# A change to a kernel

A Trainium2 kernel in Tile for eight cores. Each change is traced through the code before it is run; then its result is given, and at the end why.

## The inputs

From the reference program:

~~~python
kernel_name = 'mk_hybrid_d1_jaxref_r8_85cd35'
~~~

The reference program's inputs, by name, type and shape, before any split over the cores:

~~~text
L0_attn_a_x: bfloat16 [2, 2048, 128]
L0_attn_a_Wqkv: bfloat16 [384, 128]
L0_attn_a_Wproj: bfloat16 [128, 128]
L0_attn_a_bproj: bfloat16 [128]
L0_attn_b_W_pe: bfloat16 [8, 62]
L0_attn_b_b_pe: bfloat16 [62]
L0_attn_b_stt_energy: bfloat16 [1, 16, 1, 31]
L0_attn_b_W_fc: bfloat16 [128, 128]
L0_attn_b_gamma: bfloat16 [128]
L0_attn_b_beta: bfloat16 [128]
L0_ffn_ln_gamma: bfloat16 [128]
L0_ffn_ln_beta: bfloat16 [128]
L0_ffn_router_w: bfloat16 [8, 128]
L0_ffn_w12: bfloat16 [8, 1024, 128]
L0_ffn_w3: bfloat16 [8, 128, 512]
~~~

## The kernel

This version passes the check below. Parts that the changes do not touch are left out, as marked.

~~~python
from contextlib import ExitStack, contextmanager
import concourse.bass as bass
from concourse import mybir
from concourse.masks import make_identity
BF = mybir.dt.bfloat16
F32 = mybir.dt.float32
I32 = mybir.dt.int32
U32 = mybir.dt.uint32
AF = mybir.ActivationFunctionType
ALU = mybir.AluOpType
AX = mybir.AxisListType
ET = mybir.EngineType
ALL = [list(range(8))]
NT = 4
CAP = 1280.0
def input_shard_spec():
    return {
        "L0_attn_a_x": ("core_a", ("core_b", "hbm"), None),
        "L0_ffn_w12": (None, ("core_a", "core_b", "hbm"), None),
        "L0_ffn_w3": (None, ("core_a", "core_b", "hbm"), None),
    }
def kernel(tc, ins, outs):
    nc = tc.nc
    ins = {k: v[:] for k, v in ins.items()}
    V, S, G, T = nc.vector, nc.scalar, nc.gpsimd, nc.tensor
    def flat(ap):
        return ap.rearrange("p a b -> p (a b)")
    @contextmanager
    def after(*engines):
        with ExitStack() as st:
            for e in engines:
                prev = next((i for i in reversed(nc.cur_bb.bb.instructions) if i.engine == e), None)
                if prev is not None:
                    st.enter_context(tc.issue_after(prev))
            yield
    @contextmanager
    def ordered(*engines):
        bb = nc.cur_bb
        last = bb.bb.instructions[-1]
        yield
        assert nc.cur_bb is bb
        traced = bb.bb.instructions
        start = next(k for k in reversed(range(len(traced))) if traced[k] is last) + 1
        prev = {}
        for i in traced[start:]:
            if i.engine in engines:
                if i.engine in prev:
                    tc.add_manual_dep(i, prev[i.engine].name, mybir.DependencyInfo(mybir.DependencyClass.NoSync, mybir.DependencyReason.DATA), reason="ordered")
                prev[i.engine] = i
    STRICT = (ET.PE, ET.DVE, ET.Activation)
    with (
        tc.sbuf_pool(name="const", bufs=1) as cp,
        tc.sbuf_pool(name="work", bufs=2) as wp,
        tc.sbuf_pool(name="one", bufs=1) as op,
        tc.tile_pool(name="dram", bufs=1, space=bass.MemoryType.DRAM) as dp,
    ):
        xb = cp.tile([128, NT, 128], BF, name="xb")
        nc.sync.dma_start(out=xb[:], in_=ins["L0_attn_a_x"].rearrange("o (n p) c -> p (o n) c", p=128))
        wq_raw = cp.tile([128, 3, 128], BF, name="wq_raw")
        nc.scalar.dma_start(out=wq_raw[:], in_=ins["L0_attn_a_Wqkv"].rearrange("(j e) c -> e j c", e=128))
        w12_raw = cp.tile([128, 8, 128], BF, name="w12_raw")
        nc.sync.dma_start(out=w12_raw[:], in_=ins["L0_ffn_w12"].rearrange("e f d -> f e d"))
        w3_raw = cp.tile([128, 512], BF, name="w3_raw")
        nc.scalar.dma_start(out=w3_raw[:], in_=ins["L0_ffn_w3"].rearrange("e d f -> (e d) f"))
        wp_raw = cp.tile([128, 128], BF, name="wp_raw")
        nc.sync.dma_start(out=wp_raw[:], in_=ins["L0_attn_a_Wproj"])
        bproj_row = cp.tile([1, 128], BF, name="bproj_row")
        nc.sync.dma_start(out=bproj_row[:], in_=ins["L0_attn_a_bproj"].unsqueeze(0))
        ident = cp.tile([128, 128], BF, name="ident")
        make_identity(nc, ident[:])
        eps = cp.tile([128, 3], F32, name="eps")
        for i, v in enumerate((1e-5, 1e-10, 1e-6)):
            V.memset(eps[:, i : i + 1], v)
        ones = cp.tile([128, 128], BF, name="ones")
        V.memset(ones[:], 1.0)
        maskh = cp.tile([128, 16], BF, name="maskh")
        G.memset(maskh[:], 1.0)
        G.affine_select(out=maskh[:], in_=maskh[:], pattern=[[-8, 16]], compare_op=ALU.is_ge, fill=0.0, base=0, channel_multiplier=1)
        G.affine_select(out=maskh[:], in_=maskh[:], pattern=[[8, 16]], compare_op=ALU.is_ge, fill=0.0, base=7, channel_multiplier=-1)
        mask8 = cp.tile([128, 16, 8], BF, name="mask8")
        G.tensor_copy(mask8[:], maskh[:].unsqueeze(2).broadcast_to([128, 16, 8]))
        pid = G.partition_id()
        i8 = cp.tile([128, 8], I32, name="i8")
        G.iota(i8[:], pattern=[[1, 8]], base=0, channel_multiplier=0)
        r8 = cp.tile([128, 8], F32, name="r8")
        G.tensor_copy(r8[:], i8[:])
        i84 = cp.tile([128, 2, 4], I32, name="i84")
        G.iota(i84[:], pattern=[[0, 2], [1, 4]], base=0, channel_multiplier=0)
        q8 = cp.tile([128, 8], F32, name="q8")
        G.tensor_copy(q8[:], flat(i84[:]))
        pidf = cp.tile([128, 1], F32, name="pidf")
        G.tensor_copy(pidf[:], r8[:, bass.ds(pid, 1)])
        qf = cp.tile([128, 1], F32, name="qf")
        G.tensor_copy(qf[:], q8[:, bass.ds(pid, 1)])
        b4f = cp.tile([128, 1], F32, name="b4f")
        G.tensor_tensor(b4f[:], pidf[:], qf[:], ALU.subtract)
        b4e = cp.tile([128, 1], F32, name="b4e")
        G.tensor_scalar(b4e[:], b4f[:], 4.0, None, ALU.add)
        ge4 = cp.tile([128, 8], F32, name="ge4")
        G.tensor_scalar(ge4[:], r8[:], b4f[:], None, ALU.is_ge)
        sel_bt = cp.tile([128, 8], F32, name="sel_bt")
        G.tensor_scalar(sel_bt[:], r8[:], b4e[:], None, ALU.is_lt)
        G.tensor_tensor(sel_bt[:], sel_bt[:], ge4[:], ALU.mult)
        def stat_tiles(nm):
            return (
                op.tile([128, NT, 6], F32, name=nm + "st"),
                op.tile([128, NT, 2], F32, name=nm + "mv"),
                op.tile([128, NT], F32, name=nm + "rs"),
            )
        def stat(s, xt, n):
            V.bn_stats(s[0][:, n, :], xt[:, n, :])
            V.bn_aggr(s[1][:, n, :], s[0][:, n, :])
        def rstd(s, mul, which, a=0, b=NT):
            S.activation(s[2][:, a:b], s[1][:, a:b, 1], AF.Abs_reciprocal_sqrt, bias=eps[:, which : which + 1], scale=mul)
        def preload(func, after):
            d = wp.tile([128, 1], F32, name="dummy")
            S.activation(d[:], after, func)
        def norm(out, xt, s, n, eng=None):
            (eng or V).tensor_scalar(out, xt, s[1][:, n, 0:1], s[2][:, n : n + 1], ALU.subtract, ALU.mult)
        def late_consts(c):
            tri = c["tri"] = cp.tile([128, 128], BF, name="tri")
            G.affine_select(out=tri[:], in_=ones[:], pattern=[[1, 128]], compare_op=ALU.is_ge, fill=0.0, base=0, channel_multiplier=-1)
            pm1f = cp.tile([128, 1], F32, name="pm1f")
            G.tensor_scalar(pm1f[:], pidf[:], -1.0, None, ALU.add)
            selp = c["selp"] = cp.tile([128, 2, 8], F32, name="selp")
# ... lines 126 to 129 left out
            base_s = cp.tile([128, 1], F32, name="base_s")
            G.tensor_scalar(base_s[:], qf[:], 512.0, None, ALU.mult)
            iu = cp.tile([128, 5], I32, name="iu")
            G.iota(iu[:], pattern=[[128, 5]], base=-29, channel_multiplier=1)
            cntf = cp.tile([128, 5], F32, name="cntf")
            G.tensor_scalar(cntf[:], iu[:], base_s[:], None, ALU.add)
            posm = cp.tile([128, 1], F32, name="posm")
# ... lines 137 to 139 left out
            c["invc"] = cp.tile([128, 640], F32, name="invc")
            wblk = c["wblk"] = cp.tile([128, 62, 16], BF, name="wblk")
            G.tensor_tensor(wblk[:], wpe_rep[:].unsqueeze(2).broadcast_to([128, 62, 16]), maskh[:].unsqueeze(1).broadcast_to([128, 62, 16]), ALU.mult)
            bpeh = cp.tile([1, 62], BF, name="bpeh")
            G.tensor_copy(bpeh[:, 31:62], bpe_row[:, 31:62])
            G.tensor_scalar(bpeh[:, 0:31], bpe_row[:, 0:31], 0.5, None, ALU.mult)
            brow = c["brow"] = cp.tile([1, 62, 16], BF, name="brow")
            G.tensor_copy(brow[:], bpeh[:].unsqueeze(2).broadcast_to([1, 62, 16]))
            sttk = c["sttk"] = cp.tile([128, 31, 16], BF, name="sttk")
            G.tensor_copy(sttk[:], stt_hk[:].rearrange("p h k -> p k h"))
            CW = c["CW"] = cp.tile([128, 16, 8, 2, 9], BF, name="CW")
            cwo = c["cwo"] = cp.tile([128, 128], BF, name="cwo")
            G.memset(cwo[:], 1.0)
            skew = c["skew"] = dp.tile([NT, 128, 1024], BF, name="skew")
            c["cid"] = cp.tile([128, 544, 2], BF, name="cid")
            G.memset(c["cid"][:, 542:544, :], 0.0)
        def late_consts_dve(c):
            rcn = cp.tile([128, 5], F32, name="rcn")
            V.reciprocal(rcn[:], c["cntf"][:])
            V.tensor_tensor(rcn[:, 0:1], rcn[:, 0:1], c["posm"][:], ALU.mult)
            dg = cp.tile([128, 5, 128], F32, name="dg")
# ... lines 161 to 165 left out
            zer = cp.tile([128, 1024], BF, name="zer")
            G.memset(zer[:], 0.0)
            nc.sync.dma_start(out=c["skew"][:].rearrange("n p c -> p n c"), in_=zer[:].unsqueeze(1).broadcast_to([128, NT, 1024]))
        rep8 = cp.tile([8, 16, 8], BF, name="rep8")
        G.tensor_copy(rep8[:], ident[0:8, 0:8].unsqueeze(1).broadcast_to([8, 16, 8]))
        wf_raw = cp.tile([128, 128], BF, name="wf_raw")
        rt_raw = cp.tile([8, 128], BF, name="rt_raw")
        lngb_b = cp.tile([128, 2], BF, name="lngb_b")
        wpe8 = cp.tile([8, 62], BF, name="wpe8")
        bpe_row = cp.tile([1, 62], BF, name="bpe_row")
        stt_hk = cp.tile([128, 16, 31], BF, name="stt_hk")
        gb_bc = cp.tile([128, 2, 128], BF, name="gb_bc")
# ... lines 178 to 187 left out
        W12 = cp.tile([128, 8, 8, 128], BF, name="W12")
        W3 = cp.tile([128, 8, 4, 128], BF, name="W3")
        kve = op.tile([128, 8, 9], F32, name="kve")
        x1 = op.tile([128, NT, 128], F32, name="x1")
        s1 = stat_tiles("m1")
        C = {}
        identf = cp.tile([128, 128], F32, name="identf")
        lngb = cp.tile([128, 2], F32, name="lngb")
        ebase = cp.tile([128, 4], F32, name="ebase")
        onesf = cp.tile([128, 128], F32, name="onesf")
        tri_s = cp.tile([128, 128], BF, name="tri_s")
        sel_lt = cp.tile([128, 8], F32, name="sel_lt")
        wpe_rep = cp.tile([128, 62], BF, name="wpe_rep")
        wfcT = cp.tile([128, 128], BF, name="wfcT")
        rtT = cp.tile([128, 8], BF, name="rtT")
        par = cp.tile([128, 2], F32, name="par")
        alt = cp.tile([1, 2, 128], BF, name="alt")
        def pool_consts():
            make_identity(nc, identf[:])
            G.tensor_copy(lngb[:], lngb_b[:])
            G.memset(onesf[:], 1.0)
            G.memset(ebase[:], 2.718281828459045)
            G.affine_select(out=tri_s[:], in_=ones[:], pattern=[[1, 128]], compare_op=ALU.is_ge, fill=0.0, base=-1, channel_multiplier=-1)
            G.tensor_scalar(sel_lt[:], r8[:], pidf[:], None, ALU.is_lt)
        with (
            tc.psum_pool(name="ap", bufs=4) as pp,
            tc.psum_pool(name="at", bufs=2) as pt_,
            tc.psum_pool(name="aj", bufs=1) as pj,
        ):
            wqT = cp.tile([128, 3, 128], BF, name="wqT")
            xn = op.tile([128, NT, 128], BF, name="xn")
            xnT = op.tile([128, 512], BF, name="xnT")
            phik = op.tile([128, NT, 128], BF, name="phik")
            vx = op.tile([128, NT, 129], BF, name="vx")
            phiq = op.tile([128, 512], BF, name="phiq")
            w12m = cp.tile([128, 8, 128], BF, name="w12m")
            w3m = cp.tile([128, 4, 128], BF, name="w3m")
            wprojT = cp.tile([128, 128], BF, name="wprojT")
            kvm = op.tile([128, 16, 8], F32, name="kvm")
            kvs = op.tile([128, 9], F32, name="kvs")
            sa = stat_tiles("a")
            def phi_act(ps):
                e = wp.tile([128, 512], BF, name="phie", bufs=3)[:, 0 : ps.shape[1]]
                S.activation(e, ps, AF.Exp)
                return e
            def phi_dve(out, ps, e):
                V.tensor_scalar(e, e, 1.0, None, ALU.min)
                V.scalar_tensor_tensor(out, ps, 0.0, e, ALU.max, ALU.add)
            with ordered(*STRICT):
                preload(AF.Abs_reciprocal_sqrt, eps[:, 0:1])
                pt = pt_.tile([128, 1024], BF, name="pt", tag="t")
# ... lines 239 to 248 left out
                ptx = [pt_.tile([128, 1024], BF, name=f"ptx{i}", tag="t") for i in range(2)]
# ... lines 250 to 252 left out
                V.tensor_copy(xnT[:, 0:256], ptx[0][:, 0:256])
                S.copy(xnT[:, 256:512], ptx[1][:, 0:256])
                kps = [pp.tile([128, 2, 128], F32, name=f"kps{i}", tag="p") for i in range(2)]
                for n in range(NT):
                    T.matmul(kps[n // 2][:, n % 2, :], xnT[:, 128 * n : 128 * n + 128], wqT[:, 1, :], start=True, stop=True)
                vps = pp.tile([128, 512], F32, name="vps", tag="p")
                for n in range(NT):
                    T.matmul(vps[:, 128 * n : 128 * n + 128], xnT[:, 128 * n : 128 * n + 128], wqT[:, 2, :], start=True, stop=True)
                ek = [phi_act(flat(kps[i][:])) for i in range(2)]
                S.copy(vx[:, :, 0:128], vps[:].rearrange("p (n c) -> p n c", n=NT))
                for i in range(2):
                    phi_dve(phik[:, 2 * i : 2 * i + 2, :].rearrange("p n c -> p (n c)"), flat(kps[i][:]), ek[i])
                pt12 = pt_.tile([128, 1024], BF, name="pt12", tag="t")
                for e in range(8):
                    T.transpose(pt12[:, 128 * e : 128 * e + 128], w12_raw[:, e, :], ident[:])
                S.copy(flat(w12m[:]), pt12[:])
                qps = pp.tile([128, 512], F32, name="qps", tag="p")
                T.matmul(qps[:], wqT[:, 0, :], xnT[:], start=True, stop=True)
                kvps = pp.tile([128, 129], F32, name="kvps", tag="p")
                for n in range(NT):
                    T.matmul(kvps[:], phik[:, n, :], vx[:, n, :], start=(n == 0), stop=(n == NT - 1))
                V.tensor_tensor(kvm[:], kvps[:, 0:128].rearrange("p (h m) -> p h m", m=8), mask8[:], ALU.mult)
                V.tensor_copy(kvs[:, 8:9], kvps[:, 128:129])
# ... lines 276 to 278 left out
                pt3 = pt_.tile([128, 1024], BF, name="pt3", tag="t")
# ... lines 280 to 285 left out
                prj = [pj.tile([128, 2, 128], F32, name=f"prj{i}", tag=f"prj{i}") for i in range(2)]
# ... lines 287 to 290 left out
                ptw = pt_.tile([128, 1024], BF, name="ptw", tag="t")
# ... lines 292 to 296 left out
                wrp = pp.tile([128, 64], F32, name="wrp", tag="p")
                T.matmul(wrp[:, 0:62], flat(rep8[:]), wpe8[:], start=True, stop=True)
                for i in range(2):
                    T.matmul(wrp[:, 62 + i : 63 + i], alt[:, i, :], ones[0:1, 0:1], start=True, stop=True)
# ... lines 301 to 307 left out
                def send12(i):
                    cc.remote_dma_broadcast_einops(W12[:, :, 2 * i : 2 * i + 2, :], w12m[:, 2 * i : 2 * i + 2, :], remote_sem=s[i], repeat="R p e f -> S p R e f")
# ... lines 310 to 321 left out
            def warm(n):
                jk = pt_.tile([128, 1024], BF, name="jk", tag="t")
                for _ in range(n):
                    T.transpose(jk[:, 0:128], ident[:], ident[:])
            with ordered(*STRICT):
                kvt = op.tile([128, 8, 9], F32, name="kvt")
                V.tensor_tensor(kvt[:], kve[:], sel_bt[:].unsqueeze(2).broadcast_to([128, 8, 9]), ALU.mult)
                kvsum = op.tile([128, 9], F32, name="kvsum")
                V.tensor_reduce(kvsum[:], kvt[:].rearrange("p r f -> p f r"), AX.X, ALU.add)
                KS = op.tile([128, 128], BF, name="KS")
                V.tensor_scalar(KS[:], flat(mask8[:]), kvsum[:, 8:9], None, ALU.mult)
                warm(14)
                KV = op.tile([128, 16, 8], BF, name="KV")
                V.tensor_tensor(KV[:], kvsum[:, 0:8].unsqueeze(1).broadcast_to([128, 16, 8]), mask8[:], ALU.mult)
                attT = op.tile([128, 512], BF, name="attT")
                dn, oo = [], []
                for i in range(2):
                    d_ = pp.tile([128, 256], F32, name=f"dn{i}", tag="p")
                    T.matmul(d_[:], KS[:], phiq[:, 256 * i : 256 * i + 256], start=True, stop=True)
                    dn.append(d_)
                for i in range(2):
                    o_ = pp.tile([128, 256], F32, name=f"oo{i}", tag="p")
                    T.matmul(o_[:], flat(KV[:]), phiq[:, 256 * i : 256 * i + 256], start=True, stop=True)
                    oo.append(o_)
                warm(6)
                for i in range(2):
                    cs_ = slice(256 * i, 256 * i + 256)
                    dq = wp.tile([128, 256], F32, name="dq")
# ... lines 350 to 361 left out
                xh1 = op.tile([128, NT, 128], F32, name="xh")
                def x1_copy():
                    for i in range(2):
                        V.tensor_copy(x1[:, 2 * i : 2 * i + 2, :], prj[i][:])
                for n in range(NT):
                    norm(xh1[:, n, :], prj[n // 2][:, n % 2, :], s1, n)
        def moe(xh, nm, xin, done, hook=None, first=None, act_half=True):
            with (
                tc.psum_pool(name=nm + "m", bufs=2, reuse_waits="tile") as pm,
                tc.psum_pool(name=nm + "g", bufs=3, reuse_waits="tile") as pg,
                tc.psum_pool(name=nm + "u", bufs=3, reuse_waits="tile") as pu,
                ordered(*STRICT),
            ):
                ptf = [pm.tile([128, 256], F32, name=f"ptf{i}", tag="m") for i in range(2)]
                for n in range(NT):
                    T.transpose(ptf[n // 2][:, 128 * (n % 2) : 128 * (n % 2) + 128], xh[:, n, :], identf[:])
                xT = op.tile([128, 512], BF, name="xT")
                xTb = op.tile([128, 512], F32, name="xTb")
                xlo = op.tile([128, 512], BF, name="xlo")
# ... lines 381 to 385 left out
                for i in range(2):
                    G.tensor_scalar(xTb[:, 256 * i : 256 * i + 256], xT[:, 256 * i : 256 * i + 256], lngb[:, 1:2], None, ALU.subtract)
                if first is not None:
                    first()
                hs, ys, finished = {}, {}, []
                gate = op.tile([128, NT, 8], F32, name="gate")
                acc = op.tile([128, NT, 128], F32, name=nm + "acc")
                def ffn1(k):
                    e, c = divmod(k, 4)
                    g = pg.tile([128, 512], F32, name="g", tag="g")
                    T.matmul(g[:], W12[:, c, e, :], xT[:], start=True, stop=True)
                    sg = wp.tile([128, 512], BF, name="sg", bufs=4)
                    S.activation(sg[:], g[:], AF.Silu)
                    u = pu.tile([128, 512], F32, name="u", tag="u")
                    T.matmul(u[:], W12[:, 4 + c, e, :], xT[:], start=True, stop=True)
                    hs[k] = (sg, u)
                def hmul(k):
                    sg, u = hs[k]
                    h = wp.tile([128, 512], BF, name="h", bufs=9)
                    V.tensor_tensor(h[:], sg[:], u[:], ALU.mult)
                    hs[k] = h
                def ffn2(k):
                    e, c = divmod(k, 4)
                    if c == 0:
                        ys[e] = pm.tile([128, NT, 128], F32, name="y", tag="m")
                    y = ys[e]
                    h = hs.pop(k)
                    for n in range(NT):
                        T.matmul(y[:, n, :], h[:, 128 * n : 128 * n + 128], W3[:, :, c, 16 * e : 16 * e + 16], start=(c == 0 and n == 0), stop=(c == 3), skip_group_check=True)
                    if c == 3:
                        finished.append(e)
                yws = {}
                def evacuate(e, i):
                    y = ys[e]
                    if i == 0:
                        yws[e] = wp.tile([128, NT, 128], F32, name="yw")
                    for n in (2 * i, 2 * i + 1):
                        S.activation(yws[e][:, n, :], y[:, n, :], AF.Copy, scale=gate[:, n, e : e + 1])
                    if i == 1:
                        G.tensor_tensor(acc[:], yws[e][:], (xin if e == 0 else acc)[:], ALU.add)
                lg = pm.tile([128, NT, 8], F32, name="lg", tag="m")
                cps = pm.tile([128, NT + 1, 8], F32, name="cps", tag="m")
                lgs = op.tile([128, NT, 8], F32, name="lgs")
                srt = op.tile([128, NT, 8], F32, name="srt")
                sri = op.tile([128, NT, 8], U32, name="sri")
                idx = op.tile([128, NT, 2], F32, name="idx")
                oh = op.tile([128, 2, NT, 8], F32, name="oh")
                mask = op.tile([128, NT, 8], BF, name="mask")
                posl = op.tile([128, NT + 1, 8], F32, name="posl")
                cev = op.tile([128, 8, 8], F32, name=nm + "cev")
                d2 = op.tile([128, NT], F32, name="d2")
                sm = op.tile([128, NT], F32, name="sm")
                p12 = op.tile([128, 2, NT], F32, name="p12")
                gw = op.tile([128, 2, NT, 8], F32, name="gw")
                cm = op.tile([128, 8, 8], F32, name="cm")
                pre = op.tile([128, 8], F32, name="pre")
                kept = op.tile([128, NT, 8], F32, name="kept")
                def r_low():
                    for i in range(2):
                        V.scalar_tensor_tensor(xlo[:, 256 * i : 256 * i + 256], ptf[i][:], lngb[:, 0:1], xTb[:, 256 * i : 256 * i + 256], ALU.mult, ALU.subtract)
                def r_logits():
                    for n in range(NT):
                        T.matmul(lg[:, n, :], xT[:, 128 * n : 128 * n + 128], rtT[:], start=True, stop=False)
                        T.matmul(lg[:, n, :], xlo[:, 128 * n : 128 * n + 128], rtT[:], start=False, stop=True)
                def r_max():
                    V.tensor_scalar(lgs[:], lg[:], -1e4, 1e4, ALU.max, ALU.min)
                    for n in range(NT):
                        V.max(srt[:, n, :], lgs[:, n, :])
                    G.tensor_tensor(d2[:], srt[:, :, 1], srt[:, :, 0], ALU.subtract)
                    G.tensor_tensor(d2[:], ebase[:], d2[:], ALU.pow)
                    G.tensor_scalar(sm[:], d2[:], 1.0, 1e-12, ALU.add, ALU.add)
                def r_index():
                    for n in range(NT):
                        V.max_index(sri[:, n, :], srt[:, n, :], lgs[:, n, :])
                    G.tensor_copy(idx[:], sri[:, :, 0:2])
                def r_onehot():
                    V.tensor_tensor(
                        oh[:].rearrange("p k n e -> p n k e"),
                        r8[:].unsqueeze(1).unsqueeze(1).broadcast_to([128, NT, 2, 8]),
                        idx[:].unsqueeze(3).broadcast_to([128, NT, 2, 8]),
                        ALU.is_equal,
                    )
                    G.tensor_tensor(mask[:], oh[:, 0], oh[:, 1], ALU.add)
                def r_count():
                    V.reciprocal(p12[:, 0], sm[:])
                    for n in range(NT):
                        T.matmul(cps[:, NT, :], ones[:], mask[:, n, :], start=(n == 0), stop=(n == NT - 1))
                    for n in range(NT):
                        for m in range(n):
                            T.matmul(cps[:, n, :], ones[:], mask[:, m, :], start=(m == 0), stop=False)
                        T.matmul(cps[:, n, :], tri_s[:], mask[:, n, :], start=(n == 0), stop=True)
                def r_exchange():
                    V.tensor_copy(posl[:], cps[:])
                    with tc.collective(replica_groups=ALL, shared_outs=[cev[:]], sems=1) as cc:
                        (rsem,) = cc.sems
                        cc.remote_dma_broadcast_einops(cev[:], posl[:, NT, :], remote_sem=rsem, repeat="R p f -> S p R f")
                        with after(ET.Pool):
                            G.tensor_tensor(p12[:, 1], d2[:], p12[:, 0], ALU.mult)
                            G.tensor_tensor(gw[:], oh[:], p12[:].unsqueeze(3).broadcast_to([128, 2, NT, 8]), ALU.mult)
                            G.tensor_tensor(gate[:], gw[:, 0], gw[:, 1], ALU.add)
                        cc.wait_inc(rsem, 16, acquire=[cev[:]])
                def r_prefix():
                    G.tensor_tensor(cm[:], cev[:], sel_lt[:].unsqueeze(2).broadcast_to([128, 8, 8]), ALU.mult)
                    V.tensor_reduce(pre[:], cm[:].rearrange("p r e -> p e r"), AX.X, ALU.add)
                    V.tensor_scalar(pre[:], pre[:], -1.0, CAP - 0.5, ALU.mult, ALU.add)
                def r_kept():
                    V.tensor_tensor(kept[:], posl[:, 0:NT, :], pre[:].unsqueeze(1).broadcast_to([128, NT, 8]), ALU.is_lt)
                    G.tensor_tensor(gate[:], gate[:], kept[:], ALU.mult)
                steps = {1: [r_low], 2: [r_logits], 3: [r_max], 4: [r_index], 5: [r_onehot], 6: [r_count], 7: [r_exchange], 10: [r_prefix], 11: [r_kept]}
                todo, k2 = [], 0
                for k in range(32 + 3):
                    if k < 32:
                        ffn1(k)
                    for f in steps.get(k, []):
# ... lines 500 to 502 left out
                    if k >= 13:
                        todo += [(e, i) for e in finished if e < 6 for i in range(2)]
                        for e in finished:
                            if e == 6:
                                for n in range(NT):
                                    V.scalar_tensor_tensor(acc[:, n, :], ys[6][:, n, :], gate[:, n, 6:7], acc[:, n, :], ALU.mult, ALU.add)
                        finished.clear()
                        if todo:
                            evacuate(*todo.pop(0))
                    lag = 6 if k < 16 else max(3, 6 - (k - 12) // 4)
                    while k2 <= min(31, k - lag):
                        ffn2(k2)
                        k2 += 1
                    if k == 14 and hook is not None:
                        with after(ET.Pool, ET.SP):
                            hook()
                done(ys[7], acc, gate)
        x2 = op.tile([128, NT, 128], F32, name="x2")
        sb = stat_tiles("b")
        def done1(y, acc, gate):
            preload(AF.Abs_reciprocal_sqrt, eps[:, 0:1])
            def add(n):
                V.scalar_tensor_tensor(x2[:, n, :], y[:, n, :], gate[:, n, 7:8], acc[:, n, :], ALU.mult, ALU.add)
            def bn(n):
                V.bn_stats(sb[0][:, n, :], x2[:, n, :])
            def ag(n):
                V.bn_aggr(sb[1][:, n, :], sb[0][:, n, :])
            for f, n in ((add, 0), (add, 1), (bn, 0), (add, 2), (bn, 1), (ag, 0), (add, 3), (ag, 1), (bn, 2), (bn, 3), (ag, 2), (ag, 3)):
                f(n)
                if f is ag and n % 2:
                    rstd(sb, 1.0, 0, n - 1, n + 1)
        moe(xh1, "m1", x1, done1, lambda: late_consts_dve(C), x1_copy)
        x3 = op.tile([128, NT, 128], F32, name="x3")
        s2 = stat_tiles("m2")
        tri, selp, invc, wblk, brow, sttk, _, CW, skew, cid = (C[k] for k in ("tri", "selp", "invc", "wblk", "brow", "sttk", "par", "CW", "skew", "cid"))
        xh2 = op.tile([128, NT, 128], F32, name="xh2")
        dg = C["dg"]
        with (
            tc.psum_pool(name="bg", bufs=2, reuse_waits="tile") as pg,
            tc.psum_pool(name="bu", bufs=2, reuse_waits="tile") as pu,
            tc.psum_pool(name="bt", bufs=2, reuse_waits="tile") as pt_,
            tc.psum_pool(name="bm", bufs=2, reuse_waits="tile") as pm,
            ordered(*STRICT),
        ):
            for h_ in range(2):
                ips = pm.tile([128, 512], F32, name="ips", tag="m")
# ... lines 549 to 552 left out
            ybh = op.tile([128, NT, 128], BF, name="ybh")
            ybl = op.tile([128, NT, 128], BF, name="ybl")
            yb = op.tile([128, NT, 128], F32, name="yb")
            x2b = op.tile([128, NT, 128], F32, name="x2b")
            cs = pm.tile([128, 512], F32, name="cs", tag="m")
# ... lines 558 to 561 left out
            tail = op.tile([128, 30], F32, name="tail")
            V.tensor_copy(tail[:], cs[:, 482:512])
            te = op.tile([128, 8, 30], F32, name="te")
# ... lines 565 to 571 left out
            def bias_mm(n):
                gp = pg.tile([128, 496], F32, name="gp", tag="g")
                dps = pu.tile([128, 496], F32, name="dps", tag="u")
                T.matmul(gp[:], ones[0:1, :], brow[:, 31:62, :].rearrange("p k h -> p (k h)"), start=True, stop=False)
                T.matmul(dps[:], ones[0:1, :], brow[:, 0:31, :].rearrange("p k h -> p (k h)"), start=True, stop=False)
                gps.append(gp)
                dpss.append(dps)
            bias_mm(0)
            bias_mm(1)
            jp = op.tile([128, 2, 8], F32, name="jp")
            pre2 = op.tile([128, 2], F32, name="pre2")
            ciT = op.tile([128, 512], BF, name="ciT")
            cih = op.tile([128, 30], BF, name="cih")
# ... lines 585 to 592 left out
            def windows_pe(hb):
                pw = pt_.tile([128, 8, 128], BF, name="pw", tag="t")
                for b in range(8):
                    w0 = 64 * (8 * hb + b)
                    T.transpose(pw[:, b, :], cidf[:, w0 : w0 + 128], ident[:])
                return pw
            def windows_act(hb, pw):
                pwv = pw[:].rearrange("p b (i q d) -> p b i q d", i=2, q=8)
                for i in range(2):
                    S.activation(CW[:, 8 * hb : 8 * hb + 8, :, i, 0:8], pwv[:, :, i], AF.Copy, scale=par[:, i : i + 1])
            cv = op.tile([128, NT, 128], BF, name="cv")
            cvT = op.tile([128, 512], BF, name="cvT")
            vg = op.tile([128, NT, 128], F32, name="vg")
            sc = stat_tiles("c")
            Bts = []
            def energy_mm(n):
                gp, dps = gps[n], dpss[n]
                lhs = ciT[:, 128 * n : 128 * n + 128]
                T.matmul(gp[:], lhs, wblk[:, 31:62, :].rearrange("p k h -> p (k h)"), start=False, stop=True)
                T.matmul(dps[:], lhs, wblk[:, 0:31, :].rearrange("p k h -> p (k h)"), start=False, stop=True)
            def e_tanh(n):
                ths[n] = wp.tile([128, 496], BF, name="th")
                S.activation(ths[n][:], gps[n][:], AF.Tanh, scale=0.5)
            def e_mul(n):
                ens[n] = wp.tile([128, 31, 16], BF, name="en", bufs=3)
                V.scalar_tensor_tensor(ens[n][:].rearrange("p k h -> p (k h)"), ths[n][:], 1.0, dpss[n][:], ALU.add, ALU.mult)
            def e_add(n, eng):
                eng.tensor_tensor(ens[n][:], ens[n][:], sttk[:], ALU.add)
            mxs = {}
            def e_max(n):
                mxs[n] = wp.tile([128, 16], BF, name="mx")
                V.tensor_reduce(mxs[n][:], ens[n][:].rearrange("p k h -> p h k"), AX.X, ALU.max)
            def e_sub(n):
                V.tensor_tensor(ens[n][:], ens[n][:], mxs[n][:].unsqueeze(1).broadcast_to([128, 31, 16]), ALU.subtract)
            def e_exp(n):
                we = wp.tile([128, 31, 16], BF, name="we")
                S.activation(we[:].rearrange("p k h -> p (k h)"), ens[n][:].rearrange("p k h -> p (k h)"), AF.Exp)
                sk = skew[n]
                dst = bass.AP(sk.tensor, sk.offset, [[32 * 1024, 4], [1040, 32], [1, 496]])
                nc.sync.dma_start(out=dst, in_=we[:].rearrange("p k h -> p (k h)"))
                Bt = wp.tile([128, 1024], BF, name="Bt", bufs=4)
                nc.sync.dma_start(out=Bt[:], in_=skew[n])
                Bts.append(Bt)
# ... lines 636 to 643 left out
            e_mul(0)
            e_add(0, V)
            e_max(0)
            e_mul(1)
            e_add(1, G)
            e_sub(0)
            e_exp(0)
            e_tanh(2)
# ... lines 652 to 654 left out
            e_mul(2)
            e_add(2, G)
            e_max(1)
            e_sub(1)
            e_exp(1)
            e_tanh(3)
# ... lines 661 to 663 left out
            e_add(3, V)
            e_max(2)
# ... lines 666 to 677 left out
            for n in range(NT):
                fc = (pg if n % 2 == 0 else pu).tile([128, 128], F32, name="fc", tag="g" if n % 2 == 0 else "u")
                T.matmul(fc[:], ident[:], ybh[:, n, :], start=True, stop=False)
                T.matmul(fc[:], ident[:], ybl[:, n, :], start=False, stop=False)
                fcs.append(fc)
            ats, pos = {}, {}
            def c_trans(n):
                pa = pt_.tile([128, 8, 128], BF, name="pa", tag="t")
                Bv = Bts[n][:].rearrange("p (j q) -> p q j", q=8)
                for q in range(8):
                    T.transpose(pa[:, q, :], Bv[:, q, :], ident[:])
                ats[n] = wp.tile([128, 8, 128], BF, name="at")
                S.copy(ats[n][:], pa[:])
            def c_conv(n):
                at = ats[n]
                pos[n] = po = pm.tile([128, 8, 2, 9], F32, name="po", tag="m")
                for q in range(8):
                    for b in range(4):
                        T.matmul(po[32 * b : 32 * b + 32, q].rearrange("p i m -> p (i m)"), at[:, q, 32 * b : 32 * b + 32], CW[:, 4 * n + b, q].rearrange("p i m -> p (i m)"), start=True, stop=True, tile_position=(0, 32 * b))
            def c_norm(n):
                po = pos[n]
                rc = wp.tile([128, 8, 2], F32, name="rc")
                V.reciprocal(rc[:], po[:, :, :, 8])
                V.tensor_tensor(cv[:, n, :].rearrange("p (i q d) -> p q i d", i=2, q=8), po[:, :, :, 0:8], rc[:].unsqueeze(3).broadcast_to([128, 8, 2, 8]), ALU.mult)
            def c_fc(n):
                ptc = pt_.tile([128, 1024], BF, name="ptc", tag="t")
                T.transpose(ptc[:, 0:128], cv[:, n, :], ident[:])
                S.copy(cvT[:, 128 * n : 128 * n + 128], ptc[:, 0:128])
                T.matmul(fcs[n][:], cvT[:, 128 * n : 128 * n + 128], wfcT[:], start=False, stop=True)
            def c_stat(n):
                V.bn_stats(sc[0][:, n, :], fcs[n][:])
                V.bn_aggr(sc[1][:, n, :], sc[0][:, n, :])
                rstd(sc, 1.0, 2, n, n + 1)
                V.scalar_tensor_tensor(vg[:, n, :], fcs[n][:], sc[1][:, n, 0:1], gb_bc[:, 0, :], ALU.subtract, ALU.mult)
            def c_x3(n):
                V.scalar_tensor_tensor(x3[:, n, :], vg[:, n, :], sc[2][:, n : n + 1], x2b[:, n, :], ALU.mult, ALU.add)
                stat(s2, x3, n)
                rstd(s2, 1.0 + 1e-5, 1, n, n + 1)
            def c_xh(n):
                norm(xh2[:, n, :], x3[:, n, :], s2, n)
            c_trans(0)
            c_trans(1)
            c_conv(0)
            c_norm(0)
            c_trans(2)
            c_conv(1)
            c_fc(0)
            c_norm(1)
            c_stat(0)
            c_trans(3)
            c_conv(2)
            c_fc(1)
            c_norm(2)
            c_x3(0)
            c_stat(1)
            c_conv(3)
            c_fc(2)
            c_norm(3)
            c_xh(0)
            c_x3(1)
            c_stat(2)
            c_fc(3)
            c_xh(1)
            c_x3(2)
            c_stat(3)
            c_xh(2)
            c_x3(3)
            c_xh(3)
            preload(AF.Silu, s2[2][:, 3:4])
        ob = op.tile([128, NT, 128], BF, name="ob")
        def done2(y, acc, gate):
            for n in range(NT):
                V.scalar_tensor_tensor(ob[:, n, :], y[:, n, :], gate[:, n, 7:8], acc[:, n, :], ALU.mult, ALU.add)
        moe(xh2, "m2", x3, done2, act_half=False)
        oall = op.tile([128, 8, NT, 128], BF, name="oall")
# ... lines 753 to 756 left out
        of = outs[0][:].rearrange("b (r n p) c -> p (b r) n c", r=4, n=NT)
# ... lines 758 to 760 left out
~~~

## The check

Each version is built for the chip and then run in the instruction-level simulator with its race detector on. The run must end, and the outputs must be finite and agree with the reference within bounds. A version can fail by a data race, a semaphore race, a deadlock, NaN or inf, wrong values, a read of memory that it has not written, or a refusal by the build. The simulator fills memory that was never written with NaN and refuses most reads of bytes that still belong to an earlier tile. Tile gives a tile its slot at its first write; tiles of one tag take their slots in the order in which the code first writes them, while other ready work may be reordered; a deadlock over slots is found when the kernel is built.

## Change 1, to the kernel above

~~~diff
--- before.py
+++ after.py
@@ -210,9 +210,11 @@
             G.affine_select(out=tri_s[:], in_=ones[:], pattern=[[1, 128]], compare_op=ALU.is_ge, fill=0.0, base=-1, channel_multiplier=-1)
             G.tensor_scalar(sel_lt[:], r8[:], pidf[:], None, ALU.is_lt)
         with (
-            tc.psum_pool(name="ap", bufs=4) as pp,
+            tc.psum_pool(name="ap", bufs=2) as pp0,
+            tc.psum_pool(name="aj", bufs=1) as pj0,
+            tc.psum_pool(name="aq", bufs=2) as pp1,
+            tc.psum_pool(name="ak", bufs=1) as pj1,
             tc.psum_pool(name="at", bufs=2) as pt_,
-            tc.psum_pool(name="aj", bufs=1) as pj,
         ):
             wqT = cp.tile([128, 3, 128], BF, name="wqT")
             xn = op.tile([128, NT, 128], BF, name="xn")
@@ -252,10 +254,10 @@
                     T.transpose(ptx[n // 2][:, 128 * (n % 2) : 128 * (n % 2) + 128], xn[:, n, :], ident[:])
                 V.tensor_copy(xnT[:, 0:256], ptx[0][:, 0:256])
                 S.copy(xnT[:, 256:512], ptx[1][:, 0:256])
-                kps = [pp.tile([128, 2, 128], F32, name=f"kps{i}", tag="p") for i in range(2)]
+                kps = [p_.tile([128, 2, 128], F32, name=f"kps{i}", tag="p") for i, p_ in enumerate((pp0, pp1))]
                 for n in range(NT):
                     T.matmul(kps[n // 2][:, n % 2, :], xnT[:, 128 * n : 128 * n + 128], wqT[:, 1, :], start=True, stop=True)
-                vps = pp.tile([128, 512], F32, name="vps", tag="p")
+                vps = pp0.tile([128, 512], F32, name="vps", tag="p")
                 for n in range(NT):
                     T.matmul(vps[:, 128 * n : 128 * n + 128], xnT[:, 128 * n : 128 * n + 128], wqT[:, 2, :], start=True, stop=True)
                 ek = [phi_act(flat(kps[i][:])) for i in range(2)]
@@ -266,9 +268,9 @@
                 for e in range(8):
                     T.transpose(pt12[:, 128 * e : 128 * e + 128], w12_raw[:, e, :], ident[:])
                 S.copy(flat(w12m[:]), pt12[:])
-                qps = pp.tile([128, 512], F32, name="qps", tag="p")
+                qps = pp1.tile([128, 512], F32, name="qps", tag="p")
                 T.matmul(qps[:], wqT[:, 0, :], xnT[:], start=True, stop=True)
-                kvps = pp.tile([128, 129], F32, name="kvps", tag="p")
+                kvps = pp0.tile([128, 129], F32, name="kvps", tag="p")
                 for n in range(NT):
                     T.matmul(kvps[:], phik[:, n, :], vx[:, n, :], start=(n == 0), stop=(n == NT - 1))
                 V.tensor_tensor(kvm[:], kvps[:, 0:128].rearrange("p (h m) -> p h m", m=8), mask8[:], ALU.mult)
@@ -283,7 +285,7 @@
                 S.copy(flat(w3m[:]), pt3[:, 0:512])
                 S.copy(wprojT[:], pt3[:, 512:640])
                 preload(AF.Abs_reciprocal_sqrt, eps[:, 0:1])
-                prj = [pj.tile([128, 2, 128], F32, name=f"prj{i}", tag=f"prj{i}") for i in range(2)]
+                prj = [p_.tile([128, 2, 128], F32, name=f"prj{i}", tag="prj") for i, p_ in enumerate((pj0, pj1))]
                 for n in range(NT):
                     T.matmul(prj[n // 2][:, n % 2, :], ident[:], xb[:, n, :], start=(n % 2 == 0), stop=False, skip_group_check=True)
                 for n in range(NT):
@@ -294,7 +296,7 @@
                 V.memset(alt[:], 0.0)
                 V.memset(alt[:, 0, 0:128:2], 1.0)
                 V.memset(alt[:, 1, 1:128:2], 1.0)
-                wrp = pp.tile([128, 64], F32, name="wrp", tag="p")
+                wrp = pp1.tile([128, 64], F32, name="wrp", tag="p")
                 T.matmul(wrp[:, 0:62], flat(rep8[:]), wpe8[:], start=True, stop=True)
                 for i in range(2):
                     T.matmul(wrp[:, 62 + i : 63 + i], alt[:, i, :], ones[0:1, 0:1], start=True, stop=True)
@@ -336,11 +338,11 @@
                 attT = op.tile([128, 512], BF, name="attT")
                 dn, oo = [], []
                 for i in range(2):
-                    d_ = pp.tile([128, 256], F32, name=f"dn{i}", tag="p")
+                    d_ = (pp0, pp1)[i].tile([128, 256], F32, name=f"dn{i}", tag="p")
                     T.matmul(d_[:], KS[:], phiq[:, 256 * i : 256 * i + 256], start=True, stop=True)
                     dn.append(d_)
                 for i in range(2):
-                    o_ = pp.tile([128, 256], F32, name=f"oo{i}", tag="p")
+                    o_ = (pp0, pp1)[i].tile([128, 256], F32, name=f"oo{i}", tag="p")
                     T.matmul(o_[:], flat(KV[:]), phiq[:, 256 * i : 256 * i + 256], start=True, stop=True)
                     oo.append(o_)
                 warm(6)
@@ -360,16 +362,15 @@
                 rstd(s1, 1.0 + 1e-5, 1)
                 preload(AF.Silu, s1[2][:, 0:1])
                 xh1 = op.tile([128, NT, 128], F32, name="xh")
-                def x1_copy():
-                    for i in range(2):
-                        V.tensor_copy(x1[:, 2 * i : 2 * i + 2, :], prj[i][:])
+                def x1_copy(i):
+                    S.copy(x1[:, 2 * i : 2 * i + 2, :], prj[i][:])
                 for n in range(NT):
                     norm(xh1[:, n, :], prj[n // 2][:, n % 2, :], s1, n)
         def moe(xh, nm, xin, done, hook=None, first=None, act_half=True):
             with (
-                tc.psum_pool(name=nm + "m", bufs=2, reuse_waits="tile") as pm,
                 tc.psum_pool(name=nm + "g", bufs=3, reuse_waits="tile") as pg,
                 tc.psum_pool(name=nm + "u", bufs=3, reuse_waits="tile") as pu,
+                tc.psum_pool(name=nm + "m", bufs=2, reuse_waits="tile") as pm,
                 ordered(*STRICT),
             ):
                 ptf = [pm.tile([128, 256], F32, name=f"ptf{i}", tag="m") for i in range(2)]
@@ -385,8 +386,6 @@
                     V.tensor_scalar(xT[:, 256:512], ptf[1][:], lngb[:, 0:1], lngb[:, 1:2], ALU.mult, ALU.add)
                 for i in range(2):
                     G.tensor_scalar(xTb[:, 256 * i : 256 * i + 256], xT[:, 256 * i : 256 * i + 256], lngb[:, 1:2], None, ALU.subtract)
-                if first is not None:
-                    first()
                 hs, ys, finished = {}, {}, []
                 gate = op.tile([128, NT, 8], F32, name="gate")
                 acc = op.tile([128, NT, 128], F32, name=nm + "acc")
@@ -492,30 +491,37 @@
                     V.tensor_tensor(kept[:], posl[:, 0:NT, :], pre[:].unsqueeze(1).broadcast_to([128, NT, 8]), ALU.is_lt)
                     G.tensor_tensor(gate[:], gate[:], kept[:], ALU.mult)
                 steps = {1: [r_low], 2: [r_logits], 3: [r_max], 4: [r_index], 5: [r_onehot], 6: [r_count], 7: [r_exchange], 10: [r_prefix], 11: [r_kept]}
-                todo, k2 = [], 0
+                todo, k2, freed = [], 0, {-2: 0, -1: 0}
                 for k in range(32 + 3):
                     if k < 32:
                         ffn1(k)
+                    if k < 2 and first is not None:
+                        first(k)
                     for f in steps.get(k, []):
                         f()
                     if 1 <= k <= 32:
                         hmul(k - 1)
-                    if k >= 13:
+                    if k >= 12:
                         todo += [(e, i) for e in finished if e < 6 for i in range(2)]
-                        for e in finished:
-                            if e == 6:
-                                for n in range(NT):
-                                    V.scalar_tensor_tensor(acc[:, n, :], ys[6][:, n, :], gate[:, n, 6:7], acc[:, n, :], ALU.mult, ALU.add)
-                        finished.clear()
+                        finished[:] = [e for e in finished if e >= 6]
+                        if k >= 32 and 6 in finished:
+                            finished.remove(6)
+                            for n in range(NT):
+                                V.scalar_tensor_tensor(acc[:, n, :], ys[6][:, n, :], gate[:, n, 6:7], acc[:, n, :], ALU.mult, ALU.add)
                         if todo:
-                            evacuate(*todo.pop(0))
-                    lag = 6 if k < 16 else max(3, 6 - (k - 12) // 4)
-                    while k2 <= min(31, k - lag):
+                            e, i = todo.pop(0)
+                            evacuate(e, i)
+                            if i == 1:
+                                freed[e] = k + 1
+                    n2 = 0
+                    while k2 <= min(31, k - 3) and (k2 % 4 or freed.get(k2 // 4 - 2, 99) <= k) and (n2 < 2 or k > 30):
                         ffn2(k2)
                         k2 += 1
+                        n2 += 1
                     if k == 14 and hook is not None:
                         with after(ET.Pool, ET.SP):
                             hook()
+                assert k2 == 32, k2
                 done(ys[7], acc, gate)
         x2 = op.tile([128, NT, 128], F32, name="x2")
         sb = stat_tiles("b")
@@ -641,28 +647,28 @@
             e_tanh(1)
             bias_mm(2)
             energy_mm(2)
+            e_tanh(2)
             e_mul(0)
             e_add(0, V)
             e_max(0)
             e_mul(1)
-            e_add(1, G)
             e_sub(0)
             e_exp(0)
-            e_tanh(2)
+            e_add(1, V)
             pw0 = windows_pe(0)
             bias_mm(3)
             energy_mm(3)
+            e_tanh(3)
+            e_max(1)
             e_mul(2)
             e_add(2, G)
-            e_max(1)
             e_sub(1)
             e_exp(1)
-            e_tanh(3)
             windows_act(0, pw0)
             pw1 = windows_pe(1)
             e_mul(3)
+            e_max(2)
             e_add(3, V)
-            e_max(2)
             e_sub(2)
             e_exp(2)
             e_max(3)
@@ -680,7 +686,8 @@
                 T.matmul(fc[:], ident[:], ybh[:, n, :], start=True, stop=False)
                 T.matmul(fc[:], ident[:], ybl[:, n, :], start=False, stop=False)
                 fcs.append(fc)
-            ats, pos = {}, {}
+            ats, pos, ptcs = {}, {}, {}
+            pair = lambda a: slice(a, a + 2)
             def c_trans(n):
                 pa = pt_.tile([128, 8, 128], BF, name="pa", tag="t")
                 Bv = Bts[n][:].rearrange("p (j q) -> p q j", q=8)
@@ -699,50 +706,60 @@
                 rc = wp.tile([128, 8, 2], F32, name="rc")
                 V.reciprocal(rc[:], po[:, :, :, 8])
                 V.tensor_tensor(cv[:, n, :].rearrange("p (i q d) -> p q i d", i=2, q=8), po[:, :, :, 0:8], rc[:].unsqueeze(3).broadcast_to([128, 8, 2, 8]), ALU.mult)
-            def c_fc(n):
-                ptc = pt_.tile([128, 1024], BF, name="ptc", tag="t")
-                T.transpose(ptc[:, 0:128], cv[:, n, :], ident[:])
-                S.copy(cvT[:, 128 * n : 128 * n + 128], ptc[:, 0:128])
+            def c_ft(n):
+                ptcs[n] = pt_.tile([128, 1024], BF, name="ptc", tag="t")
+                T.transpose(ptcs[n][:, 0:128], cv[:, n, :], ident[:])
+                S.copy(cvT[:, 128 * n : 128 * n + 128], ptcs[n][:, 0:128])
+            def c_fm(n):
                 T.matmul(fcs[n][:], cvT[:, 128 * n : 128 * n + 128], wfcT[:], start=False, stop=True)
-            def c_stat(n):
-                V.bn_stats(sc[0][:, n, :], fcs[n][:])
-                V.bn_aggr(sc[1][:, n, :], sc[0][:, n, :])
-                rstd(sc, 1.0, 2, n, n + 1)
-                V.scalar_tensor_tensor(vg[:, n, :], fcs[n][:], sc[1][:, n, 0:1], gb_bc[:, 0, :], ALU.subtract, ALU.mult)
-            def c_x3(n):
-                V.scalar_tensor_tensor(x3[:, n, :], vg[:, n, :], sc[2][:, n : n + 1], x2b[:, n, :], ALU.mult, ALU.add)
-                stat(s2, x3, n)
-                rstd(s2, 1.0 + 1e-5, 1, n, n + 1)
-            def c_xh(n):
-                norm(xh2[:, n, :], x3[:, n, :], s2, n)
+            def c_stat(a):
+                for n in (a, a + 1):
+                    V.bn_stats(sc[0][:, n, :], fcs[n][:])
+                for n in (a, a + 1):
+                    V.bn_aggr(sc[1][:, n, :], sc[0][:, n, :])
+                rstd(sc, 1.0, 2, a, a + 2)
+            def c_vg(a):
+                for n in (a, a + 1):
+                    V.scalar_tensor_tensor(vg[:, n, :], fcs[n][:], sc[1][:, n, 0:1], gb_bc[:, 0, :], ALU.subtract, ALU.mult)
+            def c_x3(a):
+                for n in (a, a + 1):
+                    V.scalar_tensor_tensor(x3[:, n, :], vg[:, n, :], sc[2][:, n : n + 1], x2b[:, n, :], ALU.mult, ALU.add)
+                for n in (a, a + 1):
+                    V.bn_stats(s2[0][:, n, :], x3[:, n, :])
+                for n in (a, a + 1):
+                    V.bn_aggr(s2[1][:, n, :], s2[0][:, n, :])
+                rstd(s2, 1.0 + 1e-5, 1, a, a + 2)
+            def c_xh(a):
+                for n in (a, a + 1):
+                    norm(xh2[:, n, :], x3[:, n, :], s2, n)
             c_trans(0)
             c_trans(1)
             c_conv(0)
             c_norm(0)
             c_trans(2)
+            c_ft(0)
             c_conv(1)
-            c_fc(0)
             c_norm(1)
+            c_fm(0)
+            c_trans(3)
+            c_ft(1)
+            c_conv(2)
+            c_norm(2)
+            c_fm(1)
             c_stat(0)
-            c_trans(3)
-            c_conv(2)
-            c_fc(1)
-            c_norm(2)
+            c_vg(0)
+            c_conv(3)
+            c_ft(2)
+            c_norm(3)
+            c_fm(2)
+            c_ft(3)
+            c_fm(3)
             c_x3(0)
-            c_stat(1)
-            c_conv(3)
-            c_fc(2)
-            c_norm(3)
+            c_stat(2)
             c_xh(0)
-            c_x3(1)
-            c_stat(2)
-            c_fc(3)
-            c_xh(1)
+            c_vg(2)
             c_x3(2)
-            c_stat(3)
             c_xh(2)
-            c_x3(3)
-            c_xh(3)
             preload(AF.Silu, s2[2][:, 3:4])
         ob = op.tile([128, NT, 128], BF, name="ob")
         def done2(y, acc, gate):
~~~

### Trace

1. Hunks in order.
 - The PSUM pools `ap`(4), `at`(2), `aj`(tags prj0, prj1) become `ap`(2), `aj`(1), `aq`(2), `ak`(1), `at`(2).
 - kps, vps, qps, kvps, prj, wrp, dn and oo are redistributed over pp0/pp1/pj0/pj1.
 - `x1_copy` becomes per-half and moves from VectorE to ScalarE.
 - The moe pools are opened in the order g, u, m; `first(k)` runs after `ffn1(0)` and `ffn1(1)`.
 - The moe loop gets a lag of 3, a `freed` gate, evacuation from k = 12, and the e == 6 add at k >= 32.
 - The energy section reorders tanh, add and max; `e_add(1)` goes from G to V.
 - The conv tail splits `c_fc` into `c_ft`/`c_fm`, and stat, vg, x3 and xh handle pairs.

2. PSUM space. The attention section uses 2+1+2+1+2 = 8 banks, moe 3+3+2 = 8. Every tile is at most one 2 KiB bank: pt is 1024 × 2 B, vps is 512 × 4 B. The eight banks per partition that the Trainium skill's PSUM page gives are just filled.

3. Slots of pp0: kps0, vps, kvps, dn0, oo0. kvps takes kps0's slot, whose readers are `phi_act` and `phi_dve`, both traced earlier; kvps needs their `phik` anyway. dn0 waits for vps, read by `S.copy(vx...)`. oo0 waits for kvps, read by the `kvm` and `kvs` lines. Slots of pp1: kps1, qps, wrp, dn1, oo1. wrp waits for kps1; dn1 waits for the readers of qps and oo1 for those of wrp, both in left-out lines ahead of `warm`. No tile waits on a reader that itself needs the later tile, as far as printed lines show.

4. prj across pool closure. Does any moe tile overwrite prj before the late copy? With banks laid out in opening order: pp0 0–1, pj0 2, pp1 3–4, pj1 5, pt_ 6–7; then g 0–2, u 3–5, m 6–7.
 - k = 0: `g` in bank 0, `u` in bank 3, then `first(0)` reads prj0 in bank 2.
 - k = 1: banks 1 and 4, then `first(1)` reads prj1 in bank 5.
 - k = 2: banks 2 and 5, each after its copy in code order.
 A g tile in bank 2 must wait for prj0's release, which includes the copy. If g0 were placed in bank 2, its matmul would wait for the ScalarE copy queued behind `Silu(0)`, which needs g0: a cycle. Slots handed out in ascending order avoid it; the pool order fits that exactly. The printed lines do not fix the slot order, so a small residue stays.

5. Is `S.copy(x1[...], prj[i][:])` legal, and is x1 there in time? ScalarE reads PSUM and writes SBUF, fp32 both ways. The printed readers of x1 begin with `acc` at `evacuate(0, 1)`, k = 13, much later. The norm reads of prj are traced before moe. `prj` is captured by the closure, and the second moe passes `first=None`, so `first(k)` is skipped there.

6. Tag "m" in moe. Code order of first writes is now ptf0, ptf1, lg (k = 2), y0 (k = 3), cps (k = 6), y1 (k = 7), since `k2 <= min(31, k - 3)` lets `ffn2(0)` run at k = 3. Does y0 ahead of cps leave cps without a slot? lg and y0 take the ptf slots, last read by `r_low` at k = 1. cps takes lg's slot, released by `lgs` in `r_max` at k = 3. y1 takes cps's slot, released by `V.tensor_copy(posl[:], cps[:])` at k = 7, traced before `ffn2(4)`. VectorE reaches that copy with no need of y1: the copy wants cps, which wants mask, which wants lgs. The question closes without a cycle.

7. The gate by hand.
 - k = 3, 4, 5, 6: ffn2 0..3; e = 0 finished.
 - k = 7..10: ffn2 4..7; e = 1 finished.
 - k = 11..13: k2 = 8 blocked, since `freed.get(0, 99)` is 99 and becomes 14 at k = 13.
 - k = 12: evacuate (0,0); k = 13: (0,1).
 - k = 14: (1,0), ffn2 8 and 9. k = 15: (1,1), freed[1] = 16, ffn2 10 and 11.
 - k = 16: (2,0), ffn2 12 and 13. k = 17: (2,1), freed[2] = 18, ffn2 14. k = 18: ffn2 15.
 - k = 19: ffn2 16 and then one per trip; freed[3] = 21, freed[4] = 25, freed[5] = 29, against needs at k = 23, 27 and 31.
 - k = 30: ffn2 27, e = 6 finished. k = 34: ffn2 31, so k2 = 32 and the assert holds.
 y2 is first written after both halves of y0 are evacuated, and so on for each later expert. Expert 6 is added at k = 32, ahead of `done`, which uses y7 and acc. Experts 0–5 are evacuated by k = 28. Every expert is added once.

8. h has 9 buffers. The widest stretch is k = 14 after `hmul(13)`: h8..h13, six live. sg (4) and u (3) are released by `hmul`, one trip behind. Gate: `r_kept` is at k = 11, the first evacuation at k = 12, so the data dependency runs in code order. ScalarE may stall there on the exchange, but the exchange needs posl and Pool work, none of it behind that activation.

9. Energy section. `th` has 2 buffers: `e_tanh(2)` is now traced before `e_mul(0)`, the reader of th0. Can that lock? ScalarE waits for `e_mul(0)`, which needs only th0 and dps0; dps0 came from `energy_mm(0)`. Nothing VectorE meets first needs th2, so the wait ends. `e_tanh(3)` waits for `e_mul(1)`, traced before it. `en` has 3: `e_mul(3)` waits for `e_exp(0)`, whose ScalarE predecessor is `e_tanh(2)`, whose `th` slot waits for `e_mul(0)`. `mx` has 2: `e_max(2)` follows `e_sub(0)`. bias_mm(3) waits for gp1 and dps1, read by `e_tanh(1)` and `e_mul(1)`. Per n the order mul, add, max, sub, exp is kept; `e_max(2)` after G's add is a tracked dependency.

10. Conv tail. Tag "t" order is pa0, pa1, pa2, ptc0, pa3, ptc1, ptc2, ptc3; each waits for the ScalarE copy two places back, all traced earlier. `at` has 2: at2 waits for `c_conv(0)`, at3 for `c_conv(1)`, both ahead. po2 waits for `c_norm(0)`, po3 for `c_norm(1)`. `c_ft(n)` follows `c_norm(n)` for all n, and `c_fm(n)` its copy.

11. Pair arithmetic. `c_stat(0)` follows `c_fm(0)` and `c_fm(1)`; `c_stat(2)` follows `c_fm(2)` and `c_fm(3)`. `rstd(..., a, a + 2)` writes columns a and a+1 of `s[2]`, read by `c_x3` and `c_xh` at the same columns. `c_vg(2)` is before `c_x3(2)`. `preload(AF.Silu, s2[2][:, 3:4])` follows the last rstd. `pair` is unused. All four rows of xh2 are written.

12. Accumulation bits. By the Trainium skill's PSUM page a `first_mm` clears its whole bank in the quadrants written; y0 and cps are now open together but in separate slots, hence separate banks, and fc, po and pa tiles likewise.

13. Weighing. No printed line gives a cycle, a lost value or an unwritten read. The riskiest new access is the late read of prj after g0 and u0 are written; it closes by the bank layout of step 4, with bank 2 and bank 5 reached only at k = 2. A deadlock over slots there is the remaining fault to fear. The forecast is a pass.

Verdict before the run: it passes the check (chance of passing: 80 in 100).

### Result

The version deadlocked.

~~~text
concourse.bass_interp.DeadlockException: Deadlock detected!
Core 0, ins I-472, BassTilePoolBoundary (release boundary of pool ak) from kernel.py::216 deadlocked waiting for instruction I-534, InstTensorCopy from kernel.py::366 to complete in instruction I-472
Core 0, ins I-472, BassTilePoolBoundary (release boundary of pool ak) from kernel.py::216 deadlocked waiting for instruction I-2102, BassTileRelease from test.py::544 to start in instruction I-472
Core 0, ins I-474, BassTilePoolBoundary (release boundary of pool aj) from kernel.py::214 deadlocked waiting for instruction I-527, InstTensorCopy from kernel.py::366 to complete in instruction I-474
Core 0, ins I-474, BassTilePoolBoundary (release boundary of pool aj) from kernel.py::214 deadlocked waiting for instruction I-2101, BassTileRelease from test.py::544 to start in instruction I-474
Core 0, ins I-480, BassTilePoolBoundary (alloc boundary of pool m1g) from kernel.py::371 deadlocked waiting for instruction I-474, BassTilePoolBoundary (release boundary of pool aj) from kernel.py::214 to start in instruction I-480
Core 0, ins I-483, BassTilePoolBoundary (alloc boundary of pool m1u) from kernel.py::372 deadlocked waiting for instruction I-472, BassTilePoolBoundary (release boundary of pool ak) from kernel.py::216 to start in instruction I-483
Core 0, ins I-522, InstMatmult from kernel.py::395 deadlocked waiting for instruction I-480, BassTilePoolBoundary (alloc boundary of pool m1g) from kernel.py::371 to complete in instruction I-522
Core 0, ins I-524, InstActivation from kernel.py::397 deadlocked waiting for instruction I-522, InstMatmult from kernel.py::395 to complete in instruction I-524
Core 0, ins I-524, InstActivation from concourse/kerne
~~~

## Trying a fix

The message names a cycle over whole pools, not over banks as step 4 argued. I-522, the `g` matmul of `ffn1(0)`, waits for I-480, the alloc boundary of `m1g`; that waits for I-474, the release boundary of `aj`, which waits for I-527, the ScalarE copy of prj0. `first(0)` is traced after `ffn1(0)`, and `ordered(*STRICT)` puts that copy behind I-524, the `Silu` that needs I-522. `m1u` (I-483) likewise waits for `ak` (I-472) and the prj1 copy I-534. The message is cut after I-524. The line `first(k)` after `ffn1(k)` set it off. Both copies must precede the first `g` and `u` matmuls in ScalarE order. Placing them before the loop covers both pools without relying on bank or slot order, and keeps the per-half ScalarE copies.

~~~diff
--- before.py
+++ after.py
@@ -387,4 +387,7 @@
                 for i in range(2):
                     G.tensor_scalar(xTb[:, 256 * i : 256 * i + 256], xT[:, 256 * i : 256 * i + 256], lngb[:, 1:2], None, ALU.subtract)
+                if first is not None:
+                    for i in range(2):
+                        first(i)
                 hs, ys, finished = {}, {}, []
                 gate = op.tile([128, NT, 8], F32, name="gate")
@@ -496,6 +499,4 @@
                     if k < 32:
                         ffn1(k)
-                    if k < 2 and first is not None:
-                        first(k)
                     for f in steps.get(k, []):
                         f()
~~~

Each copy now needs only finished `prj` data and the ScalarE work traced before `ffn1(0)`, so `aj` and `ak` can release before `m1g` and `m1u` open. No tile, slot or byte is added, and the second moe still skips `first`. What remains is a second fault hidden by this early stop: the `freed` gate, the `th` slots or the conv tail. Steps 6, 7, 9 and 10 hold on a recount, so a pass is likely. Chance of passing: 86 in 100.

The patched version passed the check.

The run confirms that tracing both copies ahead of the moe loop breaks the ring, and it shows no second fault; the patched version was not run on a chip. The patch cures the fault for the check. It keeps the per-half ScalarE copies and gives up their place among the first `ffn1` calls.

"Both copies must precede the first `g` and `u` matmuls" is too strong. `first(1)` could likely follow `ffn1(0)`, whose Silu needs only g0; no run tested that.

## Why change 1 failed

The deciding rule comes from the message: a new pool's alloc boundary waits for the release boundary of the old pool beneath it, and so for that pool's last reader, whichever bank the first new tile gets.

Before the change `u` already lay over `aj`. What protected these lines was that `x1_copy` was traced before any `ffn1`, so nothing ahead of it on its engine needed a `g` or `u` tile.

On a chip. The build stops while the instructions are being ordered, so no program exists and nothing reaches a chip.

The trace in hindsight. Step 4 went wrong. It saw the danger ("the ScalarE copy queued behind `Silu(0)`, which needs g0: a cycle") and set it aside with "Slots handed out in ascending order avoid it". That assumed a wait per bank, met only by the tile that lands in bank 2.

The printed code held the evidence of the late read: the `with` that owns `pj0` and `pj1` ends before `moe` is called, while `x1_copy` still reads `prj` inside it. That the wait is per pool, even with `reuse_waits="tile"` on the new pools, is shown by the message alone. By the trace's own bank count, `m1g` (banks 0–2) spans `aj`'s bank 2 and `m1u` (3–5) spans `ak`'s bank 5. Walking the release of each closed pool to its last reader would have led to the late copies.

Step 5 asked whether the copy was legal and x1 ready in time, but not what the copy's lateness holds up. Step 13 closed this place by the same layout. It named a deadlock there as the remaining fear, and still forecast a pass.

To carry over. When a read of a tile is moved past the close of its pool, check that no instruction ahead of that read on its ordered engine needs, directly or through the order of another engine, any tile of the new pools laid over the old one, whichever bank that tile gets.
